# A change to a kernel

A Trainium2 kernel in Tile for eight cores. Each change is traced through the code before it is run; then its result is given, and at the end why.

## The reference

~~~python
import numpy as np
import jax
import jax.numpy as jnp
def _softmax(x, axis=-1):
    return jax.nn.softmax(x, axis=axis)
def _gelu(x):
    return jax.nn.gelu(x, approximate=True)
def _silu(x):
    return jax.nn.silu(x)
def _sigmoid(x):
    return jax.nn.sigmoid(x)
def _layernorm(x, axis=-1, eps=1e-05):
    m = jnp.mean(x, axis=axis, keepdims=True)
    v = jnp.var(x, axis=axis, keepdims=True)
    return (x - m) / jnp.sqrt(v + eps)
def _scatter_add(tgt, idx, src, axis=0):
    return tgt.at[idx].add(src)
def _segment_sum(src, seg, n):
    return jax.ops.segment_sum(src, seg, n)
kernel_name = 'mk_xattn_ffn_d1_seqx_r4_fa3e8d'
def setup_float32(seed: int=0):
    np.random.seed(seed)
    _w = jnp.asarray
    def _rec_inputs():
        import jax
        import jax.numpy as jnp
        _rk = jax.random.key(0)
        x = -0.0002928 + 1 * jax.random.normal(jax.random.fold_in(_rk, 1), (8, 256, 512), jnp.float32)
        _lenS = 256 - jax.random.randint(jax.random.fold_in(_rk, 7), (8,), 0, max(1, 256 // 4) + 1, jnp.int32)
        _lenS2 = 256 - jax.random.randint(jax.random.fold_in(_rk, 8), (8,), 0, max(1, 256 // 4) + 1, jnp.int32)
        fside_S2_0 = -0.00337071 + 1.01897 * jax.random.normal(jax.random.fold_in(_rk, 11), (256,), jnp.float32)
        _ctx_2048P = jax.random.normal(jax.random.fold_in(_rk, 12), (8, 16, 512), jnp.float32)
        _ctx_2048c = jax.random.dirichlet(jax.random.fold_in(_rk, 512), 0.3 * jnp.ones((16,), jnp.float32), (8, 256))
        _ctx_2048t = jnp.einsum('bsk,bkd->bsd', _ctx_2048c, _ctx_2048P)
        _ctx_2048t = _ctx_2048t * jax.lax.rsqrt(jnp.mean(jnp.square(_ctx_2048t)) + 1e-12) * 0.953939
        ctx_2048 = 0.000675642 + 1.00031 * (_ctx_2048t + 0.3 * jax.random.normal(jax.random.fold_in(_rk, 612), (8, 256, 512), jnp.float32))
        return (x, fside_S2_0, ctx_2048)
    x, fside_S2_0, ctx_2048 = _rec_inputs()
    def _L0_xattn_setup():
        import jax, jax.numpy as jnp
        import numpy as np
        key = jax.random.key(0)
        ks = jax.random.split(key, 5)
        B, D, L, NH = (2, 256, 512, 8)
        H = D // NH
        return {'v': jax.random.normal(ks[0], (B, D, L), jnp.float32), 'k': jax.random.normal(ks[1], (H, L), jnp.float32) * 0.1, 'bias': jax.random.normal(ks[2], (D,), jnp.float32), 'x1': jax.random.normal(ks[3], (B, D, L), jnp.float32), 'x2': jax.random.normal(ks[4], (B, D, L), jnp.float32), 'num_heads': NH}
    _L0_xattn_all = _L0_xattn_setup()
    _L0_xattn_in = {k: v for k, v in _L0_xattn_all.items() if k in ('k',)}
    del _L0_xattn_all
    def _L0_ffn_setup():
        import jax, jax.numpy as jnp
        import numpy as np
        HIDDEN = 512
        N_EXPERTS = 8
        N_SHARED = 2
        TOP_K = 2
        MOE_FF = 352
        SHARED_FF = N_SHARED * MOE_FF
        SCALE = 2.5
        BATCH, SEQ = (2, 256)
        key = jax.random.key(0)
        ks = jax.random.split(key, 8)
        s = 0.02
        return {'hidden_states': jax.random.normal(ks[0], (BATCH, SEQ, HIDDEN), jnp.float32), 'gate_w': jax.random.normal(ks[1], (N_EXPERTS, HIDDEN), jnp.float32) * s, 'shared_wg': jax.random.normal(ks[2], (SHARED_FF, HIDDEN), jnp.float32) * s, 'shared_wu': jax.random.normal(ks[3], (SHARED_FF, HIDDEN), jnp.float32) * s, 'shared_wd': jax.random.normal(ks[4], (HIDDEN, SHARED_FF), jnp.float32) * s, 'exp_wg': jax.random.normal(ks[5], (N_EXPERTS, MOE_FF, HIDDEN), jnp.float32) * s, 'exp_wu': jax.random.normal(ks[6], (N_EXPERTS, MOE_FF, HIDDEN), jnp.float32) * s, 'exp_wd': jax.random.normal(ks[7], (N_EXPERTS, HIDDEN, MOE_FF), jnp.float32) * s}
    _L0_ffn_all = _L0_ffn_setup()
    _L0_ffn_in = {k: v for k, v in _L0_ffn_all.items() if k in ('gate_w', 'shared_wg', 'shared_wu', 'shared_wd', 'exp_wg', 'exp_wu', 'exp_wd')}
    del _L0_ffn_all
    return {'x': x, 'fside_S2_0': fside_S2_0, 'ctx_2048': ctx_2048, 'L0_xattn_k': _L0_xattn_in['k'], 'L0_ffn_gate_w': _L0_ffn_in['gate_w'], 'L0_ffn_shared_wg': _L0_ffn_in['shared_wg'], 'L0_ffn_shared_wu': _L0_ffn_in['shared_wu'], 'L0_ffn_shared_wd': _L0_ffn_in['shared_wd'], 'L0_ffn_exp_wg': _L0_ffn_in['exp_wg'], 'L0_ffn_exp_wu': _L0_ffn_in['exp_wu'], 'L0_ffn_exp_wd': _L0_ffn_in['exp_wd']}
def reference_float32(x, fside_S2_0, ctx_2048, L0_xattn_k, L0_ffn_gate_w, L0_ffn_shared_wg, L0_ffn_shared_wu, L0_ffn_shared_wd, L0_ffn_exp_wg, L0_ffn_exp_wu, L0_ffn_exp_wd):
    import jax
    import jax.numpy as jnp
    def _L0_xattn_ref(v, k, bias, x1, x2, num_heads):
        import jax, jax.numpy as jnp
        import numpy as np
        B, D, L = v.shape
        H = D // num_heads
        fft_size = 2 * L
        vr = v.reshape(B, H, num_heads, L)
        x1r = x1.reshape(B, H, num_heads, L)
        x2r = x2.reshape(B, H, num_heads, L)
        kv = vr[:, :, :, None, :] * x2r[:, :, None, :, :]
        k_f = jnp.fft.rfft(k.astype(jnp.float32), n=fft_size)
        y = jnp.fft.irfft(jnp.fft.rfft(kv, n=fft_size) * k_f[None, :, None, None, :], n=fft_size)[..., :L]
        skip = bias.astype(jnp.float32).reshape(H, num_heads)[None, :, :, None, None]
        y = y + kv * skip
        out = jnp.einsum('bhijl,bhil->bhjl', y, x1r)
        return out.reshape(B, D, L)
    def _L0_ffn_ref(hidden_states, gate_w, shared_wg, shared_wu, shared_wd, exp_wg, exp_wu, exp_wd):
        import jax, jax.numpy as jnp
        import numpy as np
        HIDDEN = 512
        N_EXPERTS = 8
        N_SHARED = 2
        TOP_K = 2
        MOE_FF = 352
        SHARED_FF = N_SHARED * MOE_FF
        SCALE = 2.5
        BATCH, SEQ = (2, 256)
        B, S, D = hidden_states.shape
        T = B * S
        xf = hidden_states.reshape(T, D)
        scores = jax.nn.sigmoid(xf @ gate_w.T)
        topk_w, topk_idx = jax.lax.top_k(scores, TOP_K)
        topk_w = topk_w / (topk_w.sum(axis=-1, keepdims=True) + 1e-20)
        topk_w = topk_w * SCALE
        shared_out = jax.nn.silu(xf @ shared_wg.T) * (xf @ shared_wu.T) @ shared_wd.T
        h = jax.nn.silu(jnp.einsum('td,efd->etf', xf, exp_wg)) * jnp.einsum('td,efd->etf', xf, exp_wu)
        all_out = jnp.einsum('etf,edf->etd', h, exp_wd)
        picked = all_out[topk_idx, jnp.arange(T)[:, None]]
        routed_out = (topk_w[..., None] * picked).sum(axis=1)
        return (shared_out + routed_out).reshape(B, S, D)
    x = x + _L0_xattn_ref(_layernorm(x, axis=-1), L0_xattn_k, fside_S2_0, ctx_2048, ctx_2048, 8)
    x = x + _L0_ffn_ref(_layernorm(x, axis=-1), L0_ffn_gate_w, L0_ffn_shared_wg, L0_ffn_shared_wu, L0_ffn_shared_wd, L0_ffn_exp_wg, L0_ffn_exp_wu, L0_ffn_exp_wd)
    return x
_drawn_inputs = setup_float32
def setup_float32(seed=0):
    import zlib
    import numpy as np
    out = dict(_drawn_inputs(seed))
    spreads = {}
    factors = {'L0_ffn_gate_w': 5.244,
     'L0_ffn_shared_wg': 5.792,
     'L0_ffn_shared_wu': 5.672,
     'L0_ffn_shared_wd': 5.672,
     'L0_ffn_exp_wg': 4.618,
     'L0_ffn_exp_wu': 4.499,
     'L0_ffn_exp_wd': 4.514}
    for name, (base, spread) in spreads.items():
        noise = np.random.default_rng([zlib.crc32(name.encode()), seed]).standard_normal(out[name].shape)
        drawn = base * np.exp(spread * noise) if base else spread * noise
        out[name] = jnp.asarray(drawn.astype(out[name].dtype))
    for name, factor in factors.items():
        out[name] = (out[name] * factor).astype(out[name].dtype)
    return out
def setup_inputs():
    return {k: jnp.asarray(v).astype(jnp.bfloat16) for k, v in setup_float32(0).items()}
def reference(**inputs):
    out = reference_float32(**{k: v.astype(jnp.float32) for k, v in inputs.items()})
    return jax.tree.map(lambda v: v.astype(jnp.bfloat16), out)
~~~

## The kernel

This version passes the check below.

~~~python
from concourse import bass, mybir
from concourse.replica_groups import get_cc_xor_peer_info
AX = ("core_a", "core_b", "hbm")
F32, F32R, F16, BF, I32 = mybir.dt.float32, mybir.dt.float32r, mybir.dt.float16, mybir.dt.bfloat16, mybir.dt.int32
ALU = mybir.AluOpType
ACT = mybir.ActivationFunctionType
NE, FF, SF, D = 8, 352, 704, 512
SC = 64
def input_shard_spec():
    return {
        "x": (None, AX, None),
        "ctx_2048": (None, AX, None),
        "L0_xattn_k": (AX, None),
        "fside_S2_0": (AX,),
    }
def kernel(tc, ins, outs):
    nc = tc.nc
    x, ctx, k, skip = ins["x"], ins["ctx_2048"], ins["L0_xattn_k"], ins["fside_S2_0"]
    gw = ins["L0_ffn_gate_w"]
    out = outs[0]
    V, S, P, T = nc.vector, nc.scalar, nc.gpsimd, nc.tensor
    with tc.sbuf_pool(name="const", bufs=1) as cp, tc.sbuf_pool(name="wts", bufs=1) as wp, \
            tc.sbuf_pool(name="act", bufs=1) as ap, tc.sbuf_pool(name="work", bufs=2) as wk, \
            tc.psum_pool(name="ps", bufs=2) as psp:
        def bank(shape, dt, name, tag):
            return psp.tile(shape, dt, name=name, tag=tag, bufs={"mi": 2, "yy": 4, "ac": 2}[tag])
        x_sb = cp.tile([128, 2, 512], BF, name="x_sb")
        c_sb = cp.tile([128, 2, 512], BF, name="c_sb")
        TT = cp.tile([128, 4, 512], BF, name="TT")
        sk = cp.tile([16, 2], BF, name="sk")
        E16 = cp.tile([16, 128], BF, name="E16")
        skf = cp.tile([128, 2], F32, name="skf")
        gwn = cp.tile([8, 512], BF, name="gwn")
        kpad = cp.tile([4, 640], BF, name="kpad")
        tl = cp.tile([128, 1], F32, name="tl")
        def tok_src(t, tt):
            return bass.AP(t, tt * 16 * 512, [[512, 16], [32 * 512, 8], [1, 512]])
        V.memset(kpad[:, 0:128], 0.0)
        V.memset(tl[:], 0.0)
        kp = kpad[:]
        wgT = wp.tile([128, 4, NE * FF], BF, name="wgT")
        wuT = wp.tile([128, 4, NE * FF], BF, name="wuT")
        wdT = wp.tile([128, 3, NE, D], BF, name="wdT")
        sgT = wp.tile([128, 4, SF], BF, name="sgT")
        suT = wp.tile([128, 4, SF], BF, name="suT")
        sdT = wp.tile([128, 6, D], BF, name="sdT")
        wg, wu, wd = ins["L0_ffn_exp_wg"], ins["L0_ffn_exp_wu"], ins["L0_ffn_exp_wd"]
        order = tc.manual_schedule(engines={mybir.EngineType.SP, mybir.EngineType.Activation, mybir.EngineType.PE,
                                            mybir.EngineType.DVE, mybir.EngineType.Pool})
        order.__enter__()
        nc.sync.dma_start(out=x_sb[:, 0, :], in_=tok_src(x, 0))
        S.dma_start(out=kpad[:, 128:640], in_=k[:, :])
        nc.sync.dma_start(out=c_sb[:, 0, :], in_=tok_src(ctx, 0))
        S.dma_start(out=x_sb[:, 1, :], in_=tok_src(x, 1))
        S.dma_start(out=c_sb[:, 1, :], in_=tok_src(ctx, 1))
        S.activation(out=tl[:], in_=tl[:], func=ACT.Silu)
        S.dma_start(out=sk[:], in_=bass.AP(skip, 0, [[1, 16], [16, 2]]))
        S.dma_start(out=gwn[:], in_=gw[:, :])
        for h in range(4):
            nc.sync.dma_start(out=TT[:, h, :], in_=bass.AP(kp.tensor, kpad[h : h + 1, 128:129].offset, [[kp.ap[0][0], 1], [-1, 128], [1, 512]]))
        nc.sync.dma_start_transpose(out=sgT[:], in_=ins["L0_ffn_shared_wg"][:, :])
        nc.sync.dma_start_transpose(out=suT[:], in_=ins["L0_ffn_shared_wu"][:, :])
        nc.sync.dma_start_transpose(out=sdT[:, 0:5, :], in_=ins["L0_ffn_shared_wd"][:, 0:640])
        nc.sync.dma_start_transpose(out=sdT[:, 5:6, :], in_=ins["L0_ffn_shared_wd"][:, 576:704])
        for e in range(0, NE, 2):
            for o, i in ((wgT, wg), (wuT, wu)):
                nc.sync.dma_start_transpose(out=o[:, :, e * FF : (e + 2) * FF], in_=i[e : e + 2].rearrange("e f d -> (e f) d"))
        for e in range(0, NE, 4):
            nc.sync.dma_start_transpose(out=wdT[:, 0:2, e : e + 4, :].rearrange("p b e d -> p b (e d)"), in_=wd[e : e + 4, :, 0:256].rearrange("e d f -> (e d) f"))
            nc.sync.dma_start_transpose(out=wdT[:, 2:3, e : e + 4, :].rearrange("p b e d -> p b (e d)"), in_=wd[e : e + 4, :, 224:352].rearrange("e d f -> (e d) f"))
        warm = cp.tile([128, 512], BF, name="warm")
        ones = cp.tile([128, 128], F32, name="ones")
        oneb = cp.tile([128, 128], BF, name="oneb")
        idf = cp.tile([128, 128], F32, name="idf")
        idb = cp.tile([128, 128], BF, name="idb")
        idh = cp.tile([128, 128], F16, name="idh")
        idr = cp.tile([128, 128], F32R, name="idr")
        ut = cp.tile([128, 128], BF, name="ut")
        ET = cp.tile([16, 128], BF, name="ET")
        iota = cp.tile([128, 128], F16, name="iota")
        ebase = cp.tile([128, 8], F32, name="ebase")
        eps = cp.tile([128, 1], F32, name="eps")
        mhalf = cp.tile([128, 1], F32, name="mhalf")
        V.memset(warm[:], 0.0)
        V.memset(ones[:], 1.0)
        V.memset(eps[:], 1e-5)
        V.memset(mhalf[:], -0.5)
        V.memset(ebase[:], 2.718281828459045)
        P.affine_select(out=idf[:], in_=ones[:], pattern=[[-1, 128]], compare_op=ALU.is_equal, fill=0.0, base=0, channel_multiplier=1)
        P.affine_select(out=ET[:], in_=ones[0:16, :], pattern=[[-8, 2], [0, 8], [-1, 8]], compare_op=ALU.is_equal, fill=0.0, base=0, channel_multiplier=1)
        P.affine_select(out=E16[:], in_=ones[0:16, :], pattern=[[-1, 16], [0, 8]], compare_op=ALU.is_equal, fill=0.0, base=0, channel_multiplier=1)
        V.tensor_copy(idh[:], idf[:])
        V.tensor_copy(idb[:], idf[:])
        P.tensor_copy(idr[:], idf[:])
        wps = bank([128, 512], F32, "wps", "mi")
        for i in range(9):
            T.matmul(wps[:], lhsT=warm[:, 0:128], rhs=warm[:], start=True, stop=True)
        at_open = tc.sbuf_pool(name="att", bufs=2)
        at = at_open.__enter__()
        G = cp.tile([128, 2, 128], F32R, name="G")
        gwT = cp.tile([128, 4, 8], BF, name="gwT")
        xT = ap.tile([128, 4, 256], F16, name="xT")
        cT = ap.tile([128, 4, 256], F16, name="cT")
        x1 = ap.tile([128, 2, 512], F32, name="x1")
        xlT = ap.tile([128, 4, 256], F16, name="xlT")
        xn = ap.tile([128, 2, 512], F16, name="xn")
        xnT = ap.tile([128, 4, 256], F16, name="xnT")
        def ln_stats(src, nm):
            st = wk.tile([128, 6], F32, name="st")
            mv = wk.tile([128, 2], F32, name="mv" + nm)
            rs = wk.tile([128, 1], F32, name="rs" + nm)
            V.bn_stats(out=st[:], in_=src)
            V.bn_aggr(out=mv[:], in_=st[:])
            P.tensor_tensor(rs[:], mv[:, 1:2], eps[:], ALU.add)
            P.tensor_tensor(rs[:], rs[:], mhalf[:], ALU.pow)
            return mv, rs
        vt, st1 = {}, {}
        accs = [bank([128, 512], F32, f"acc{t}", "ac") for t in range(2)]
        def turn_ctx(tt):
            tq = bank([128, 4, 128], BF, "tpc", "mi")
            for lc in range(4):
                T.transpose(tq[:, lc, :], c_sb[:, tt, lc * 128 : (lc + 1) * 128], idb[:])
            S.copy(cT[:, :, tt * 128 : (tt + 1) * 128], tq[:])
        def norm(tt):
            mv, rs = st1[tt]
            v = at.tile([128, 512], F16, name="v")
            V.tensor_scalar(out=v[:], in0=x_sb[:, tt, :], scalar1=mv[:, 0:1], scalar2=rs[:], op0=ALU.subtract, op1=ALU.mult)
            vt[tt] = v
        def turn_val(tt):
            v = vt[tt]
            tp = bank([128, 4, 128], F16, "tpv", "mi")
            for lc in range(4):
                T.transpose(tp[:, lc, :], v[:, lc * 128 : (lc + 1) * 128], idh[:])
            (S.copy if tt else V.tensor_copy)(xT[:, :, tt * 128 : (tt + 1) * 128], tp[:])
        sks = {}
        def skip_sum():
            skp = bank([128, 2], F32, "skp", "mi")
            T.matmul(skp[:], lhsT=E16[:], rhs=sk[:], start=True, stop=True)
            S.copy(skf[:], skp[:])
            gps = bank([128, 128], F32, "gps", "mi")
            T.matmul(gps[:], lhsT=ET[:], rhs=ET[:], start=True, stop=True)
            for tt in range(2):
                S.activation(out=G[:, tt, :], in_=gps[:], func=ACT.Copy, scale=skf[:, tt : tt + 1])
        def skip_prod(tt):
            pr = at.tile([128, 512], F32R, name="pr")
            P.tensor_tensor(pr[:], vt[tt][:], c_sb[:, tt, :], ALU.mult)
            sks[tt] = pr
        def skip_term(tt):
            sps = bank([128, 512], F32, "sps", "mi")
            T.matmul(sps[:], lhsT=G[:, tt, :], rhs=sks[tt][:], start=True, stop=True)
            ss = at.tile([128, 512], F32, name="ss")
            S.copy(ss[:], sps[:])
            sm = at.tile([128, 512], F32R, name="sm")
            P.tensor_tensor(sm[:], ss[:], c_sb[:, tt, :], ALU.mult)
            sks[tt] = sm
        def add_skip(tt):
            T.matmul(accs[tt][:], lhsT=idr[:], rhs=sks[tt][:], start=False, stop=False, skip_group_check=True)
        kvs, zs = {}, {}
        def make_kv(pr2, lc, second=V):
            for hh, eng in enumerate((V, second)):
                t0 = pr2 * 128 + hh * 64
                t = at.tile([128, 8, 8, 8], F16, name=f"kv{lc}_{hh}")
                eng.tensor_tensor(
                    t[:],
                    xT[:, lc, t0 : t0 + 64].rearrange("p (i b) -> p i b", b=8).unsqueeze(2).to_broadcast([128, 8, 8, 8]),
                    cT[:, lc, t0 : t0 + 64].rearrange("p (j b) -> p j b", b=8).unsqueeze(1).to_broadcast([128, 8, 8, 8]),
                    ALU.mult)
                kvs[pr2, lc, hh] = t
        def conv(pr2, a, share=False):
            z = at.tile([128, 8, 2, 64], F16, name="z", bufs=3)
            zs[pr2, a] = z
            for hh in range(2):
                t0 = pr2 * 128 + hh * 64
                y = bank([128, 512], F32, "y", "yy")
                for m in range(a + 1):
                    dl = a - m
                    T.matmul(y[:], lhsT=TT[:, 2 * pr2 + hh, dl * 128 : (dl + 1) * 128],
                             rhs=kvs[pr2, m, hh][:].rearrange("p i j b -> p (i j b)"), start=(m == 0), stop=(m == a))
                cb = cT[:, a, t0 : t0 + 64].rearrange("p (i b) -> p i b", b=8).unsqueeze(2).to_broadcast([128, 8, 8, 8])
                eng = V
                if share and hh:
                    ys = at.tile([128, 512], F32, name="ys")
                    S.copy(ys[:], y[:])
                    y, eng = ys, P
                eng.tensor_tensor(z[:, :, hh, :].rearrange("p i (j b) -> p i j b", b=8), y[:].rearrange("p (i j b) -> p i j b", i=8, j=8), cb, ALU.mult)
        def start_acc(tt):
            T.matmul(accs[tt][:], lhsT=idb[:], rhs=x_sb[:, tt, :], start=True, stop=False, skip_group_check=True)
        def fold(pr2, a):
            for i in range(8):
                T.matmul(accs[pr2][:, a * 128 : (a + 1) * 128], lhsT=zs[pr2, a][:, i].rearrange("p h t -> p (h t)"), rhs=idh[:],
                         start=False, stop=(i == 7 and a == 3), skip_group_check=True)
        def router_consts():
            gtp = bank([128, 4, 8], BF, "gtp", "mi")
            for dc in range(4):
                T.transpose(gtp[:, dc, :], gwn[:, dc * 128 : (dc + 1) * 128], idb[0:8, 0:8])
            S.copy(gwT[:], gtp[:])
            V.memset(oneb[:], 1.0)
            P.affine_select(out=ut[:], in_=ones[:], pattern=[[1, 128]], compare_op=ALU.is_gt, fill=0.0, base=0, channel_multiplier=-1)
            P.iota(iota[:], pattern=[[1, 128]], base=-1000, channel_multiplier=0, allow_small_or_imprecise_dtypes=True)
        mask = ap.tile([128, 2, 8], BF, name="mask")
        wn = ap.tile([128, 2, 8], F16, name="wn")
        posm = ap.tile([128, 2, 8], F16, name="posm")
        sel = ap.tile([128, 2, NE, SC], F16, name="sel")
        selw = ap.tile([128, 2, NE, SC], F16, name="selw")
        selT = ap.tile([128, 4, 2, 128], F16, name="selT")
        xg = ap.tile([128, 4, 4, 4, SC], F16, name="xg")
        hh = ap.tile([128, NE, 3, 2 * SC], BF, name="hh")
        R = {}
        def router_stats(tt):
            R["st", tt] = ln_stats(accs[tt][:], "2")
            S.copy(x1[:, tt, :], accs[tt][:])
        def router_norm(tt):
            mv, rs = R["st", tt]
            t32 = wk.tile([128, 512], F32, name="t32")
            xl = wk.tile([128, 512], F16, name="xl")
            V.tensor_scalar(out=xn[:, tt, :], in0=x1[:, tt, :], scalar1=mv[:, 0:1], scalar2=rs[:], op0=ALU.subtract, op1=ALU.mult)
            V.tensor_scalar(out=t32[:], in0=x1[:, tt, :], scalar1=mv[:, 0:1], scalar2=rs[:], op0=ALU.subtract, op1=ALU.mult)
            V.tensor_tensor(xl[:], t32[:], xn[:, tt, :], ALU.subtract)
            R["xl", tt] = xl
        def router_turn(tt, low):
            src = R["xl", tt] if low else xn[:, tt, :]
            tp = bank([128, 4, 128], F16, "tpm", "mi")
            for dc in range(4):
                T.transpose(tp[:, dc, :], src[:, dc * 128 : (dc + 1) * 128], idh[:])
            S.copy((xlT if low else xnT)[:, :, tt * 128 : (tt + 1) * 128], tp[:])
        def router_top(tt):
            ts = slice(tt * 128, (tt + 1) * 128)
            lg = bank([128, 8], F32, "lg", "mi")
            for n, w in enumerate((xnT, xlT)):
                for dc in range(4):
                    T.matmul(lg[:], lhsT=w[:, dc, ts], rhs=gwT[:, dc, :], start=(n == 0 and dc == 0), stop=(n == 1 and dc == 3))
            lgs = wk.tile([128, 8], F32, name="lgs")
            sg = wk.tile([128, 8], F32, name="sgm")
            m8 = wk.tile([128, 8], F32, name="m8")
            V.max(out=m8[:], in_=lg[:])
            V.tensor_scalar(out=mask[:, tt, :], in0=lg[:], scalar1=m8[:, 1:2], scalar2=None, op0=ALU.is_ge)
            S.copy(lgs[:], lg[:])
            R["top", tt] = lgs, sg, m8
        def router_exp(tt):
            lgs, sg, _ = R["top", tt]
            V.tensor_scalar(out=sg[:], in0=lgs[:], scalar1=-1.0, scalar2=80.0, op0=ALU.mult, op1=ALU.min)
            P.tensor_tensor(sg[:], ebase[:], sg[:], ALU.pow)
        def router_slots(tt):
            pos = bank([128, 8], F32, "pos", "mi")
            T.matmul(pos[:], lhsT=ut[:], rhs=mask[:, tt, :], start=True, stop=True)
            V.scalar_tensor_tensor(out=posm[:, tt, :], in0=mask[:, tt, :], scalar=-1000.0, in1=pos[:], op0=ALU.mult, op1=ALU.add)
            for dst, src in ORD[tt]:
                n = len(range(8)[src])
                V.tensor_tensor(sel[:, tt, dst, :], iota[:, 0:SC].unsqueeze(1).to_broadcast([128, n, SC]),
                                posm[:, tt, src].unsqueeze(2).to_broadcast([128, n, SC]), ALU.is_equal)
        def router_weights(tt):
            lgs, sg, m8 = R["top", tt]
            mk = wk.tile([128, 8], F32, name="mk")
            ssum = wk.tile([128, 1], F32, name="ssum")
            V.tensor_scalar(out=sg[:], in0=sg[:], scalar1=1.0, scalar2=None, op0=ALU.add)
            V.reciprocal(sg[:], sg[:])
            V.scalar_tensor_tensor(out=mk[:], in0=lgs[:], scalar=m8[:, 1:2], in1=sg[:], op0=ALU.is_ge, op1=ALU.mult, accum_out=ssum[:])
            V.tensor_scalar(out=ssum[:], in0=ssum[:], scalar1=1e-20, scalar2=None, op0=ALU.add)
            V.reciprocal(ssum[:], ssum[:])
            V.tensor_scalar(out=wn[:, tt, :], in0=mk[:], scalar1=ssum[:], scalar2=2.5, op0=ALU.mult, op1=ALU.mult)
            for dst, src in ORD[tt]:
                n = len(range(8)[src])
                P.tensor_tensor(selw[:, tt, dst, :], sel[:, tt, dst, :], wn[:, tt, src].unsqueeze(2).to_broadcast([128, n, SC]), ALU.mult)
        ORD = [[(slice(0, 8), slice(0, 8))], [(slice(1, 8, 2), slice(0, 8, 2)), (slice(0, 8, 2), slice(1, 8, 2))]]
        oacc = []
        sh = {}
        def shared_up(tt, b2):
            gu = bank([128, 2, 2, 128], F32, "gu", "yy")
            for q, w in ((0, sgT), (1, suT)):
                for n in range(2):
                    b = 2 * b2 + n
                    f0 = b * 128 if b < 5 else 576
                    for dc in range(4):
                        T.matmul(gu[:, q, n, :], lhsT=w[:, dc, f0 : f0 + 128], rhs=xnT[:, dc, tt * 128 : (tt + 1) * 128],
                                 start=(dc == 0), stop=(dc == 3))
            sg = wk.tile([128, 2, 128], BF, name="ssg")
            h = wk.tile([128, 2, 128], BF, name="shh", bufs=3)
            S.activation(out=sg[:], in_=gu[:, 0], func=ACT.Silu)
            sh[tt, b2] = h, sg, gu
        def shared_mul(tt, b2):
            h, sg, gu = sh[tt, b2]
            V.tensor_tensor(h[:], sg[:], gu[:, 1], ALU.mult)
            sh[tt, b2] = h
        def shared_down(tt, b2):
            for n in range(2):
                b = 2 * b2 + n
                kk = 64 if b == 4 else 128
                T.matmul(oacc[tt][:], lhsT=sh[tt, b2][0:kk, n, :], rhs=sdT[0:kk, b, :], start=(b == 0), stop=False, skip_group_check=True)
        xa = xg[:]
        XG = xa.ap[0][0]
        def gather(tt, engines):
            for dc in range(4):
                gp = bank([128, NE * SC], F32, "gp", "yy")
                T.matmul(gp[:], lhsT=xn[:, tt, dc * 128 : (dc + 1) * 128], rhs=sel[:, tt].rearrange("p e s -> p (e s)"), start=True, stop=True)
                first, step = ((0, 3), (2, -1))[tt]
                dst = bass.AP(xa.tensor, xa.offset + (dc * 16 + first) * SC, [[XG, 128], [4 * SC, 4], [step * SC, 2], [1, SC]])
                engines[dc](dst, gp[:].rearrange("p (a q s) -> p a q s", a=4, q=2))
        def slots_first(tt):
            stp = bank([128, 4, 128], F16, "stp", "mi")
            for a in range(4):
                T.transpose(stp[:, a, :], selw[:, tt, 2 * a : 2 * a + 2, :].rearrange("p e s -> p (e s)"), idh[:])
            (S.copy if tt else V.tensor_copy)(selT[:, :, tt, :], stp[:])
        def gate_up(e):
            gp = bank([128, 3, 128], F32, "ge", "yy")
            up = bank([128, 3, 128], F32, "ue", "yy")
            for q, w in ((gp, wgT), (up, wuT)):
                for b in range(3):
                    f0 = e * FF + (0, 128, 224)[b]
                    for dc in range(4):
                        T.matmul(q[:, b, :], lhsT=w[:, dc, f0 : f0 + 128], rhs=xg[:, dc, e // 2, 2 * (e % 2) : 2 * (e % 2) + 2, :].rearrange("p t s -> p (t s)"),
                                 start=(dc == 0), stop=(dc == 3))
            sg = wk.tile([128, 3, 128], BF, name="rsg")
            S.activation(out=sg[:], in_=gp[:], func=ACT.Silu)
            V.tensor_tensor(hh[:, e], sg[:], up[:], ALU.mult)
        st1[0] = ln_stats(x_sb[:, 0, :], "1_0")
        turn_ctx(0)
        norm(0)
        st1[1] = ln_stats(x_sb[:, 1, :], "1_1")
        turn_val(0)
        make_kv(0, 0)
        make_kv(0, 1, P)
        start_acc(0)
        conv(0, 0, True)
        norm(1)
        turn_ctx(1)
        make_kv(0, 2)
        skip_prod(0)
        conv(0, 1)
        turn_val(1)
        skip_prod(1)
        fold(0, 0)
        make_kv(0, 3)
        skip_sum()
        conv(0, 2)
        fold(0, 1)
        skip_term(0)
        make_kv(1, 0)
        make_kv(1, 1)
        conv(0, 3)
        router_consts()
        fold(0, 2)
        skip_term(1)
        start_acc(1)
        make_kv(1, 2)
        conv(1, 0)
        add_skip(0)
        fold(0, 3)
        router_stats(0)
        make_kv(1, 3)
        conv(1, 1)
        fold(1, 0)
        router_norm(0)
        conv(1, 2)
        fold(1, 1)
        conv(1, 3)
        router_turn(0, False)
        router_turn(0, True)
        add_skip(1)
        fold(1, 2)
        router_top(0)
        fold(1, 3)
        router_stats(1)
        oacc.append(bank([128, 512], F32, "o0", "ac"))
        shared_up(0, 0)
        shared_mul(0, 0)
        shared_up(0, 1)
        router_norm(1)
        router_exp(0)
        shared_mul(0, 1)
        shared_up(0, 2)
        router_slots(0)
        router_turn(1, False)
        shared_down(0, 0)
        router_turn(1, True)
        shared_down(0, 1)
        shared_mul(0, 2)
        router_top(1)
        gather(0, [S.copy] * 4)
        at_open.__exit__(None, None, None)
        ov_open = tc.sbuf_pool(name="late", bufs=1)
        ov = ov_open.__enter__()
        oacc.append(bank([128, 512], F32, "o1", "ac"))
        router_slots(1)
        shared_down(0, 2)
        shared_up(1, 0)
        router_exp(1)
        gather(1, [V.tensor_copy, S.copy, V.tensor_copy, S.copy])
        shared_mul(1, 0)
        shared_up(1, 1)
        shared_mul(1, 1)
        router_weights(0)
        shared_up(1, 2)
        shared_mul(1, 2)
        router_weights(1)
        cnt = bank([128, 16], F32, "cnt", "mi")
        T.matmul(cnt[:], lhsT=oneb[:], rhs=mask[:].rearrange("p t e -> p (t e)"), start=True, stop=True)
        cmax = ap.tile([128, 1], F32, name="cmax")
        cmi = ap.tile([128, 1], I32, name="cmi")
        V.tensor_reduce(out=cmax[:], in_=cnt[:], axis=mybir.AxisListType.X, op=ALU.max)
        V.tensor_copy(cmi[:], cmax[:])
        every = [ov.tile([128, 8, 2, 256], BF, name=f"every{q}") for q in range(2)]
        for e in range(NE):
            gate_up(e)
            if e in (3, 5):
                slots_first((e - 3) // 2)
        for b2 in range(3):
            shared_down(1, b2)
        order.__exit__(None, None, None)
        tc.no_sync_barrier()
        over = nc.values_load(cmi[0:1, 0:1], min_val=0, max_val=128)
        with tc.If(over > SC):
            with tc.For_i(0, NE, 1) as e:
                s2 = ov.tile([128, 2, SC], F16, name="s2")
                w2 = ov.tile([128, 2, SC], F16, name="w2")
                wT2 = ov.tile([SC, 2, 128], F16, name="wT2")
                xg2 = ov.tile([128, 4, 2, SC], F16, name="xg2")
                h2 = ov.tile([128, 3, 2, SC], BF, name="h2")
                g2 = ov.tile([128, 3, 128], BF, name="g2")
                ye2 = ov.tile([SC, 512], BF, name="ye2")
                for tt in range(2):
                    V.tensor_tensor(s2[:, tt, :], iota[:, SC : 2 * SC], posm[:, tt, bass.ds(e, 1)].to_broadcast([128, SC]), ALU.is_equal)
                    V.tensor_tensor(w2[:, tt, :], s2[:, tt, :], wn[:, tt, bass.ds(e, 1)].to_broadcast([128, SC]), ALU.mult)
                    gp = bank([128, 4, SC], F32, "gp2", "yy")
                    for dc in range(4):
                        T.matmul(gp[:, dc, :], lhsT=xn[:, tt, dc * 128 : (dc + 1) * 128], rhs=s2[:, tt, :], start=True, stop=True)
                    V.tensor_copy(xg2[:, :, tt, :], gp[:])
                    tp = bank([SC, 128], F16, "tp2", "mi")
                    T.transpose(tp[:], w2[:, tt, :], idh[:])
                    V.tensor_copy(wT2[:, tt, :], tp[:])
                g3 = bank([128, 3, 128], F32, "g3", "yy")
                u3 = bank([128, 3, 128], F32, "u3", "yy")
                for q, w in ((g3, wgT), (u3, wuT)):
                    for b in range(3):
                        for dc in range(4):
                            T.matmul(q[:, b, :], lhsT=w[:, dc, bass.ds(e * FF + (0, 128, 224)[b], 128)], rhs=xg2[:, dc].rearrange("p t s -> p (t s)"),
                                     start=(dc == 0), stop=(dc == 3))
                S.activation(out=g2[:], in_=g3[:], func=ACT.Silu)
                V.tensor_tensor(h2[:].rearrange("p b t s -> p b (t s)"), g2[:], u3[:], ALU.mult)
                for tt in range(2):
                    yp = bank([SC, 512], F32, "yp2", "mi")
                    for b in range(3):
                        kk = 96 if b == 1 else 128
                        T.matmul(yp[:], lhsT=h2[0:kk, b, tt, :], rhs=wdT[0:kk, b, bass.ds(e, 1), :].rearrange("p e d -> p (e d)"), start=(b == 0), stop=(b == 2))
                    V.tensor_copy(ye2[:], yp[:])
                    ep = bank([128, 512], F32, "ep", "yy")
                    T.matmul(ep[:], lhsT=wT2[:, tt, :], rhs=ye2[:], start=True, stop=True)
                    V.tensor_tensor(x1[:, tt, :], x1[:, tt, :], ep[:], ALU.add)
        def down(a, q):
            yp = bank([128, 2, 256], F32, "yp", "yy")
            for n in range(2):
                e = 2 * a + n
                for b in range(3):
                    kk = 96 if b == 1 else 128
                    T.matmul(yp[:, n, :], lhsT=hh[0:kk, e, b, :], rhs=wdT[0:kk, b, e, 256 * q : 256 * q + 256], start=(b == 0), stop=(b == 2), skip_group_check=True)
            ys = wk.tile([128, 2, 256], BF, name="yse", bufs=4)
            S.copy(ys[0:64], yp[0:64])
            yb = ys[64:128, 1, :]
            V.tensor_copy(bass.AP(yb.tensor, yb.offset, [yb.ap[0], [-256, 2], [1, 256]]), yp[64:128])
            return ys
        def combine(a, q, tt, ys):
            T.matmul(oacc[tt][:, 256 * q : 256 * q + 256], lhsT=selT[:, a, tt, :], rhs=ys[:, tt, :], start=False, stop=(a == 3), skip_group_check=True)
        def finish(q, tt):
            V.tensor_tensor(every[q][:, 0, tt, :], oacc[tt][:, 256 * q : 256 * q + 256], x1[:, tt, 256 * q : 256 * q + 256], ALU.add)
        def store(q, tt):
            nc.sync.dma_start(
                out=bass.AP(out, tt * 16 * 512 + 256 * q, [[512, 16], [256 * 512, 8], [32 * 512, 8], [1, 256]]),
                in_=every[q][:, :, tt, :])
        def send(cc, n, q, tts):
            def part(r):
                return every[q][:, r, tts, :].rearrange("p t l -> p (t l)")
            for arm in tc.SwitchCoreId([mybir.EngineType.Pool, mybir.EngineType.SP], n=128):
                rank = arm.logical % 8
                base = arm.logical - rank
                if rank:
                    to = get_cc_xor_peer_info(arm.logical, rank)
                    cc.remote_dma(part(rank), part(0), remote_sem=cc.sems[n], pid=to.peer_pid, routing_id=to.peer_routing_id, dma_engine_mask=to.peer_dma_mask)
                else:
                    if n == 0:
                        cc.wait_entry_barrier(synchronizes=[])
                    inc = sum(bin(get_cc_xor_peer_info(base + r, r).peer_dma_mask).count("1") for r in range(1, 8))
                    cc.wait_inc(cc.sems[n], inc, acquire=[every[q][:, 1:8, tts, :]])
                    for tt in range(tts.start, tts.stop):
                        store(q, tt)
        with tc.collective(replica_groups=[list(range(8))], shared_outs=[e[:] for e in every], sems=3) as cc:
            ys = [[down(0, 0)], []]
            for a in range(1, 4):
                ys[0].append(down(a, 0))
                for tt in range(2):
                    combine(a - 1, 0, tt, ys[0][a - 1])
            ys[1].append(down(0, 1))
            for tt in range(2):
                combine(3, 0, tt, ys[0][3])
                finish(0, tt)
            send(cc, 0, 0, slice(0, 2))
            for a in range(1, 4):
                ys[1].append(down(a, 1))
            for a in range(3):
                for tt in range(2):
                    combine(a, 1, tt, ys[1][a])
            for tt in range(2):
                combine(3, 1, tt, ys[1][3])
                finish(1, tt)
                send(cc, 1 + tt, 1, slice(tt, tt + 1))
        ov_open.__exit__(None, None, None)
~~~

## The check

Each version is built for the chip and then run in the instruction-level simulator with its race detector on. The run must end, and the outputs must be finite and agree with the reference within bounds. A version can fail by a data race, a semaphore race, a deadlock, NaN or inf, wrong values, a read of memory that it has not written, or a refusal by the build. The simulator fills memory that was never written with NaN and refuses most reads of bytes that still belong to an earlier tile. Tile gives a tile its slot at its first write; tiles of one tag take their slots in the order in which the code first writes them, while other ready work may be reordered; a deadlock over slots is found when the kernel is built. The race detector takes semaphore waits and drains, with what follows from them, as order. Queue order serves between TensorE's matmuls and transposes, except in the row-tile case below; on another engine it does not order a compute instruction's write after an earlier compute instruction's read, whatever the distance. It also counts as data races, when nothing orders them, two engines on one PSUM bank and 32-partition quadrant, reads included; two matmuls from different row tiles of one tiling mode into one bank and quadrant; and two Pool instructions in which different Q7 cores both read or both write the same 16 partitions, the cores being counted from each operand's start partition. A wait on an engine's compute instruction covers its earlier compute instructions. Most reads of SBUF or PSUM bytes last written under another tensor's name are refused, padding included.

## Change 1, to the kernel above

~~~diff
--- before.py
+++ after.py
@@ -41,8 +41,9 @@
         wgT = wp.tile([128, 4, NE * FF], BF, name="wgT")
         wuT = wp.tile([128, 4, NE * FF], BF, name="wuT")
         wdT = wp.tile([128, 3, NE, D], BF, name="wdT")
-        sgT = wp.tile([128, 4, SF], BF, name="sgT")
-        suT = wp.tile([128, 4, SF], BF, name="suT")
+        sgT = wp.tile([128, 4, 640], BF, name="sgT")
+        suT = wp.tile([128, 4, 640], BF, name="suT")
+        smT = wp.tile([128, 4, 128], BF, name="smT")
         sdT = wp.tile([128, 6, D], BF, name="sdT")
         wg, wu, wd = ins["L0_ffn_exp_wg"], ins["L0_ffn_exp_wu"], ins["L0_ffn_exp_wd"]
         order = tc.manual_schedule(engines={mybir.EngineType.SP, mybir.EngineType.Activation, mybir.EngineType.PE,
@@ -58,8 +59,9 @@
         S.dma_start(out=gwn[:], in_=gw[:, :])
         for h in range(4):
             nc.sync.dma_start(out=TT[:, h, :], in_=bass.AP(kp.tensor, kpad[h : h + 1, 128:129].offset, [[kp.ap[0][0], 1], [-1, 128], [1, 512]]))
-        nc.sync.dma_start_transpose(out=sgT[:], in_=ins["L0_ffn_shared_wg"][:, :])
-        nc.sync.dma_start_transpose(out=suT[:], in_=ins["L0_ffn_shared_wu"][:, :])
+        for n, (o, i) in enumerate(((sgT, ins["L0_ffn_shared_wg"]), (suT, ins["L0_ffn_shared_wu"]))):
+            nc.sync.dma_start_transpose(out=o[:], in_=i[0:640, :])
+            nc.sync.dma_start_transpose(out=smT[:, :, 64 * n : 64 * n + 64], in_=i[640:704, :])
         nc.sync.dma_start_transpose(out=sdT[:, 0:5, :], in_=ins["L0_ffn_shared_wd"][:, 0:640])
         nc.sync.dma_start_transpose(out=sdT[:, 5:6, :], in_=ins["L0_ffn_shared_wd"][:, 576:704])
         for e in range(0, NE, 2):
@@ -151,7 +153,8 @@
             ss = at.tile([128, 512], F32, name="ss")
             S.copy(ss[:], sps[:])
             sm = at.tile([128, 512], F32R, name="sm")
-            P.tensor_tensor(sm[:], ss[:], c_sb[:, tt, :], ALU.mult)
+            P.tensor_tensor(ss[:], ss[:], c_sb[:, tt, :], ALU.mult)
+            P.tensor_tensor(sm[:], ss[:], x_sb[:, tt, :], ALU.add)
             sks[tt] = sm
         def add_skip(tt):
             T.matmul(accs[tt][:], lhsT=idr[:], rhs=sks[tt][:], start=False, stop=False, skip_group_check=True)
@@ -183,12 +186,10 @@
                     S.copy(ys[:], y[:])
                     y, eng = ys, P
                 eng.tensor_tensor(z[:, :, hh, :].rearrange("p i (j b) -> p i j b", b=8), y[:].rearrange("p (i j b) -> p i j b", i=8, j=8), cb, ALU.mult)
-        def start_acc(tt):
-            T.matmul(accs[tt][:], lhsT=idb[:], rhs=x_sb[:, tt, :], start=True, stop=False, skip_group_check=True)
         def fold(pr2, a):
             for i in range(8):
                 T.matmul(accs[pr2][:, a * 128 : (a + 1) * 128], lhsT=zs[pr2, a][:, i].rearrange("p h t -> p (h t)"), rhs=idh[:],
-                         start=False, stop=(i == 7 and a == 3), skip_group_check=True)
+                         start=(i == 0 and a == 0), stop=(i == 7 and a == 3), skip_group_check=True)
         def router_consts():
             gtp = bank([128, 4, 8], BF, "gtp", "mi")
             for dc in range(4):
@@ -269,23 +270,32 @@
             for q, w in ((0, sgT), (1, suT)):
                 for n in range(2):
                     b = 2 * b2 + n
-                    f0 = b * 128 if b < 5 else 576
+                    if b == 5 and q:
+                        continue
                     for dc in range(4):
-                        T.matmul(gu[:, q, n, :], lhsT=w[:, dc, f0 : f0 + 128], rhs=xnT[:, dc, tt * 128 : (tt + 1) * 128],
-                                 start=(dc == 0), stop=(dc == 3))
+                        T.matmul(gu[:, q, n, :], lhsT=smT[:, dc, :] if b == 5 else w[:, dc, b * 128 : b * 128 + 128],
+                                 rhs=xnT[:, dc, tt * 128 : (tt + 1) * 128], start=(dc == 0), stop=(dc == 3))
             sg = wk.tile([128, 2, 128], BF, name="ssg")
             h = wk.tile([128, 2, 128], BF, name="shh", bufs=3)
-            S.activation(out=sg[:], in_=gu[:, 0], func=ACT.Silu)
+            if b2 < 2:
+                S.activation(out=sg[:], in_=gu[:, 0], func=ACT.Silu)
+            else:
+                S.activation(out=sg[:, 0], in_=gu[:, 0, 0], func=ACT.Silu)
+                S.activation(out=sg[64:128, 1], in_=gu[0:64, 0, 1], func=ACT.Silu)
             sh[tt, b2] = h, sg, gu
         def shared_mul(tt, b2):
             h, sg, gu = sh[tt, b2]
-            V.tensor_tensor(h[:], sg[:], gu[:, 1], ALU.mult)
+            if b2 < 2:
+                V.tensor_tensor(h[:], sg[:], gu[:, 1], ALU.mult)
+            else:
+                V.tensor_tensor(h[:, 0], sg[:, 0], gu[:, 1, 0], ALU.mult)
+                V.tensor_tensor(h[64:128, 1], sg[64:128, 1], gu[64:128, 0, 1], ALU.mult)
             sh[tt, b2] = h
         def shared_down(tt, b2):
             for n in range(2):
                 b = 2 * b2 + n
-                kk = 64 if b == 4 else 128
-                T.matmul(oacc[tt][:], lhsT=sh[tt, b2][0:kk, n, :], rhs=sdT[0:kk, b, :], start=(b == 0), stop=False, skip_group_check=True)
+                k0 = 64 if b == 5 else 0
+                T.matmul(oacc[tt][:], lhsT=sh[tt, b2][k0:128, n, :], rhs=sdT[k0:128, b, :], start=(b == 0), stop=False, skip_group_check=True)
         xa = xg[:]
         XG = xa.ap[0][0]
         def gather(tt, engines):
@@ -319,7 +329,6 @@
         turn_val(0)
         make_kv(0, 0)
         make_kv(0, 1, P)
-        start_acc(0)
         conv(0, 0, True)
         norm(1)
         turn_ctx(1)
@@ -340,7 +349,6 @@
         router_consts()
         fold(0, 2)
         skip_term(1)
-        start_acc(1)
         make_kv(1, 2)
         conv(1, 0)
         add_skip(0)
@@ -355,8 +363,8 @@
         conv(1, 3)
         router_turn(0, False)
         router_turn(0, True)
+        fold(1, 2)
         add_skip(1)
-        fold(1, 2)
         router_top(0)
         fold(1, 3)
         router_stats(1)
@@ -465,22 +473,23 @@
             nc.sync.dma_start(
                 out=bass.AP(out, tt * 16 * 512 + 256 * q, [[512, 16], [256 * 512, 8], [32 * 512, 8], [1, 256]]),
                 in_=every[q][:, :, tt, :])
-        def send(cc, n, q, tts):
-            def part(r):
-                return every[q][:, r, tts, :].rearrange("p t l -> p (t l)")
+        def send(cc, q, parts):
             for arm in tc.SwitchCoreId([mybir.EngineType.Pool, mybir.EngineType.SP], n=128):
                 rank = arm.logical % 8
                 base = arm.logical - rank
                 if rank:
                     to = get_cc_xor_peer_info(arm.logical, rank)
-                    cc.remote_dma(part(rank), part(0), remote_sem=cc.sems[n], pid=to.peer_pid, routing_id=to.peer_routing_id, dma_engine_mask=to.peer_dma_mask)
-                else:
-                    if n == 0:
-                        cc.wait_entry_barrier(synchronizes=[])
-                    inc = sum(bin(get_cc_xor_peer_info(base + r, r).peer_dma_mask).count("1") for r in range(1, 8))
-                    cc.wait_inc(cc.sems[n], inc, acquire=[every[q][:, 1:8, tts, :]])
-                    for tt in range(tts.start, tts.stop):
-                        store(q, tt)
+                elif q == 0:
+                    cc.wait_entry_barrier(synchronizes=[])
+                for n, tts in parts:
+                    if rank:
+                        cc.remote_dma(every[q][:, rank, tts, :].rearrange("p t l -> p (t l)"), every[q][:, 0, tts, :].rearrange("p t l -> p (t l)"),
+                                      remote_sem=cc.sems[n], pid=to.peer_pid, routing_id=to.peer_routing_id, dma_engine_mask=to.peer_dma_mask)
+                    else:
+                        inc = sum(bin(get_cc_xor_peer_info(base + r, r).peer_dma_mask).count("1") for r in range(1, 8))
+                        cc.wait_inc(cc.sems[n], inc, acquire=[every[q][:, 1:8, tts, :]])
+                        for tt in range(tts.start, tts.stop):
+                            store(q, tt)
         with tc.collective(replica_groups=[list(range(8))], shared_outs=[e[:] for e in every], sems=3) as cc:
             ys = [[down(0, 0)], []]
             for a in range(1, 4):
@@ -491,7 +500,7 @@
             for tt in range(2):
                 combine(3, 0, tt, ys[0][3])
                 finish(0, tt)
-            send(cc, 0, 0, slice(0, 2))
+            send(cc, 0, [(0, slice(0, 2))])
             for a in range(1, 4):
                 ys[1].append(down(a, 1))
             for a in range(3):
@@ -500,5 +509,5 @@
             for tt in range(2):
                 combine(3, 1, tt, ys[1][3])
                 finish(1, tt)
-                send(cc, 1 + tt, 1, slice(tt, tt + 1))
+            send(cc, 1, [(1, slice(0, 1)), (2, slice(1, 2))])
         ov_open.__exit__(None, None, None)
~~~

### Trace

1. Inventory, in diff order.
 - `sgT` and `suT` shrink to [128,4,640]; new `smT` is [128,4,128].
 - Two transposes become four: rows 0:640, then rows 640:704 into `smT` columns 0:64 (gate) and 64:128 (up).
 - `skip_term`: Pool multiplies `ss` in place, then adds `x_sb` into `sm`.
 - `start_acc` is removed with both calls; `fold` gets `start=(i == 0 and a == 0)`.
 - `shared_up`, `shared_mul` and `shared_down`: block 5 comes from `smT`, with a partition shift 0→64 on ScalarE and K=64 at partitions 64:128.
 - `add_skip(1)` moves behind `fold(1, 2)`.
 - `send` takes a list of parts; the q=1 half becomes one switch over sems 1 and 2.

2. Space. The old pair takes 2 × 4·704·2 = 11264 bytes per partition. The new trio takes 2 × 5120 + 1024 = 11264. Nothing grows.

3. Transposes. Is a 64-row source legal? `i[640:704, :]` is [64,512], and its output `smT[:, :, 0:64]` is [128,4,64] with row pitch 128. The Trainium skill's DMA page asks for a 2-byte dtype, a partition dim that is a multiple of 16, 32-byte alignment and an SBUF destination. The dtype is bf16, 64 rows qualify, and the half offset is 128 bytes. The issuer is `nc.sync`, the same stream as every other transpose, so no second transposing stream appears. Together the two halves fill all of `smT` before any PE read, and Tile makes the PE wait for them.

4. Start flags, tt=0. Without `start_acc`, who clears the bits? PE order into `accs[0]` is fold(0,0), fold(0,1), fold(0,2), add_skip(0), fold(0,3).
 - fold(0,0), i=0 has start=True on columns 0:128, with M=128. The Trainium skill's PSUM page says this clears the bits of the whole 2 KiB bank on every quadrant written, hence all 512 columns.
 - i=1..7 find bits set and add.
 - fold(0,1), i=0, columns 128:256: bits are clear, so it overwrites the NaN fill; i=1..7 add. fold(0,2) does the same on 256:384.
 - add_skip(0) covers 0:512: it adds on 0:384 and overwrites on 384:512, setting those bits. fold(0,3) then adds.
 The result holds folds plus `sm` in every column.

5. Start flags, tt=1. The order is fold(1,0), fold(1,1), fold(1,2), add_skip(1), fold(1,3). The start is again the first write, and add_skip(1) overwrites only 384:512 before fold(1,3) adds. Had add_skip come before fold(pr,0), its sum would be wiped; neither tile does that. `skip_group_check=True` stands on all of these calls.

6. Slots of tag "ac". First writes are now fold(0,0) for acc0 and fold(1,0) for acc1, then o0 and o1, in that order. o0's first write, shared_down(0,0), follows router_stats(0), the last reader of acc0. Tag `z` has 3 slots: conv(1,3) is the eighth tile and reuses the slot of z(1,0), whose fold(1,0) comes earlier on the PE. No cycle arises, and the moved add_skip(1) waits only for `sm` of skip_term(1), long since queued on Pool.

7. The x term. `sm` = ss·c + x, and the identity matmul delivers it, so x enters once per tt, replacing `start_acc`. Is the in-place product hazardous? It reads and writes the same elements of `ss`. The next Pool add reads that output with the same start partition, so each core reads only its own 16 partitions, and Tile's tracking supplies the wait. `ss` has 2 buffers for two calls. `x_sb` is in the constant pool and never rewritten. Precision: x is now rounded in F32R with the skip sum, which was already carried in F32R and is of comparable or larger size. The added error is of the same order as before.

8. shared_up, b2=2. b=4 uses columns 512:640 of both weights. b=5, q=0 uses `smT`: output rows 0:64 are the gate of features 640..703, rows 64:128 the up of the same features, in `gu[:, 0, 1]`. q=1, b=5 is skipped, so `gu[:, 1, 1]` stays unwritten. Is it read? The new activations read `gu[:, 0, 0]` and `gu[0:64, 0, 1]`; the products read `gu[:, 1, 0]` and `gu[64:128, 0, 1]`. Nobody touches the hole. Each start clears bits only, so earlier finished groups in the bank keep their data.

9. Partition shift. `S.activation(out=sg[64:128, 1], in_=gu[0:64, 0, 1])` has 64 partitions in, starting at 0, and 64 out, starting at 64. Each operand takes its partitions from its own dim 0, and both starts are quadrant boundaries. The Trainium skill states no ban on differing input and output starts, and its Vector model of held instructions keeps input and output start quadrants as separate quantities. The product then has `sg[64:128, 1]` in SBUF and `gu[64:128, 0, 1]` in PSUM: one PSUM input, equal starts.

10. Bank conflict question. The first product (DVE, all quadrants of `gu`) depends by data on the first activation only, while the second activation reads quadrants 0 and 1 of the same bank. Both activations are traced in `shared_up`, before `shared_mul`. Tile serializes any same-bank pair of two engines within one tensor, reads included, so the product waits for the second activation. The bank's next user waits for the tile's release.

11. shared_down. b=4 uses 128 rows with `sdT` block 4 = features 512..639. b=5 uses partitions 64:128; `sdT` block 5 holds 576..703, so partitions 64..127 are 640..703, matching `h[64:128, 1]`. All 704 features count once. `h[0:64, 1]` is unwritten and not read. Row tiles: K=64 at partition 64 is row tile 64 of the 64-row mode. The b=4 use of row tile 0 at K=64 is gone, and every other writer of `oacc` has 128 rows, so two row tiles of one mode never meet in that bank.

12. send. q=0 passes `[(0, slice(0, 2))]`: rank 0 waits at the entry barrier once, then on sem 0, then makes two stores, as before. q=1: ranks 1..7 issue tt=0 with sem 1 and tt=1 with sem 2; rank 0 waits for sem 1, stores tt=0, waits for sem 2, stores tt=1. Can the later transfer fill the earlier count? The semaphores are distinct, each waited once with the full mask count. Both finishes precede the switch, so sources are ready. Senders never wait for rank 0's later steps, so no loop of waits forms. `acquire` names exactly the bytes stored, by tt. The internals of `cc` are not printed.

13. Weighing. No fault was found. The riskiest access is `add_skip` over a column range whose bits are still clear, closed by fold(·,0)'s bank-wide clear and by fold(·,3) coming last. Next are the partition-shifted activation and the two-part arm, whose builder rules are not all visible. The forecast is a pass.

Verdict before the run: it passes the check (chance of passing: 83 in 100).

### Result

The version passed the check.

## Why change 1 passed

A near version gave wrong values:

~~~text
AssertionError: relative error 6.261598e-01 > 2e-2
assert 0.6261598100223521 < 0.02
~~~

From that version to this one (the hunks that bear on the fault; 3 others are left out):

~~~diff
--- before.py
+++ after.py
@@ -158,6 +158,5 @@
             sks[tt] = sm
         def add_skip(tt):
-            for c0, c1 in ((0, 384), (384, 512)):
-                T.matmul(accs[tt][:, c0:c1], lhsT=idr[:], rhs=sks[tt][:, c0:c1], start=(c0 > 0), stop=False, skip_group_check=True)
+            T.matmul(accs[tt][:], lhsT=idr[:], rhs=sks[tt][:], start=False, stop=False, skip_group_check=True)
         kvs, zs = {}, {}
         def make_kv(pr2, lc, second=V):
@@ -191,5 +190,5 @@
             for i in range(8):
                 T.matmul(accs[pr2][:, a * 128 : (a + 1) * 128], lhsT=zs[pr2, a][:, i].rearrange("p h t -> p (h t)"), rhs=idh[:],
-                         start=(i == 0 and a < 3), stop=(i == 7 and a == 3), skip_group_check=True)
+                         start=(i == 0 and a == 0), stop=(i == 7 and a == 3), skip_group_check=True)
         def router_consts():
             gtp = bank([128, 4, 8], BF, "gtp", "mi")
~~~

The easiest place to break is the shared bank of `accs[tt]`: four column groups build up in one 2 KiB bank, and `add_skip`, issued before the fourth, writes across all 512 columns. The Trainium skill's PSUM page gives the deciding rule: a matmul with the start flag clears the written-bits of the whole bank on the quadrants it writes, not the data, and a later matmul without it overwrites wherever a bit is clear. `start=(i == 0 and a == 0)` keeps the sum right. The only clear comes before any other write, so `add_skip` adds on columns 0:384 and overwrites only 384:512, which `fold(tt, 3)` then adds to.

The near version had `start=(i == 0 and a < 3)`. Its `fold(tt, 1)` and `fold(tt, 2)` cleared the bits of finished columns again. After `fold(tt, 2)` only 256:384 had bits set, so the 0:384 piece of `add_skip`, sent with start False, replaced the convolution sums in columns 0:256 by `sm`. Its 384:512 piece, with start True, did no damage. Half the columns lost their convolution term, which likely gives the finite `relative error 6.261598e-01`; the message names no column.

On a chip. No chip run of this version is shown, and a pass in the simulator leaves that open.

The trace in hindsight. Step 4 decided it: it runs the bits by column, and the near version does not keep that clear single: three folds and the second piece of `add_skip` each clear the bank.

Two steps contain false words. Step 12: "`acquire` names exactly the bytes stored, by tt". The store reads `every[q][:, :, tt, :]`, slots 0 to 7, while acquire lists `1:8`; slot 0 is local and ordered by `finish`. Also "then on sem 0" and "rank 0 waits for sem 1, stores tt=0, waits for sem 2" are loose: `cc.wait_inc` executes nothing here, and the stores that read the acquired bytes wait. Step 13: "and by fold(·,3) coming last": after the one clear either order gives the same sum.

Step 7's size comparison for F32R was an estimate. The pass does not settle that comparison; it shows, for the checker, that the rounding stays within bounds and that step 9's shift is accepted.

To carry over. When start flags are moved among column groups that share a PSUM bank, run the written-bits by column through every matmul in issue order, and check that no start follows a group that a later non-start matmul still has to add to.
